# A change to a kernel

A Trainium2 kernel in raw Bass. Each change is traced through the code before it is run; then its result is given, and at the end why.

## The inputs

From the reference program:

~~~python
kernel_name = 'mk_gnn_preln_d4_gnn_r32_db1a64'
~~~

The reference program's inputs, by name, type and shape:

~~~text
x: float32 [3125, 256]
src: int32 [53125]
dst: int32 [53125]
edge_attr_3: float32 [53125, 3]
edge_type_3: int32 [53125]
edge_weight: float32 [53125]
node_type_4: int32 [3125]
L0_gnn_W: float32 [256, 256]
L0_gnn_b: float32 [256]
L0_gnn_W1: float32 [256, 256]
L0_gnn_b1: float32 [256]
L0_gnn_W2: float32 [256, 256]
L0_gnn_b2: float32 [256]
L1_gnn_W: float32 [256, 256]
L1_gnn_b: float32 [256]
L2_gnn_W_Q: float32 [3, 4, 8, 32, 32]
L2_gnn_W_K: float32 [3, 4, 8, 32, 32]
L2_gnn_W_V: float32 [3, 4, 8, 32, 32]
L2_gnn_W_E: float32 [3, 3, 8, 32, 32]
L2_gnn_mu: float32 [3, 8, 3]
L2_gnn_Wo: float32 [3, 256, 256]
L2_gnn_bo: float32 [3, 256]
L2_gnn_ln1_g: float32 [3, 256]
L2_gnn_ln1_b: float32 [3, 256]
L2_gnn_ln2_g: float32 [3, 256]
L2_gnn_ln2_b: float32 [3, 256]
L2_gnn_w1: float32 [3, 256, 1024]
L2_gnn_b1: float32 [3, 1024]
L2_gnn_w2: float32 [3, 1024, 256]
L2_gnn_b2: float32 [3, 256]
L2_gnn_out_g: float32 [256]
L2_gnn_out_b: float32 [256]
L3_gnn_W: float32 [256, 256]
L3_gnn_a_src: float32 [8, 32]
L3_gnn_a_dst: float32 [8, 32]
L3_gnn_edge_W: float32 [256, 3]
L3_gnn_edge_b: float32 [256]
L3_gnn_bias: float32 [256]
~~~

## The kernel

This version passes the check below. Parts that the changes do not touch are left out, as marked.

~~~python
import concourse.bass as bass
from concourse import mybir
from contextlib import ExitStack
F32 = mybir.dt.float32
I32 = mybir.dt.int32
ALU = mybir.AluOpType
ACT = mybir.ActivationFunctionType
AX = mybir.AxisListType
P = 128
N = 3125
NB = 25
NP = NB * P
D = 256
# ... lines 14 to 18 left out
T = 418
ER = P * T
EF = 8
SF = 4
PAIR = 2 * P
NPR = (E + NB * (PAIR - 1)) // PAIR
GP = 4
GT = 2 * GP
NG = NPR // GP
S = 3
NT = 2 * NPR
# ... lines 30 to 33 left out
assert NPR % (2 * GP) == 0 and NG % S == 1 and NB % U == 0 and T % 22 == 0
def wait(eng, sem, value):
    if isinstance(value, int) and value <= 0:
        return
    eng.wait_ge(sem, value)
    if not isinstance(value, int):
        eng.nop(nofuse=True)
def at(tensor, index):
    if isinstance(index, int):
        return tensor[:, index, :]
    return tensor[:, bass.ds(index, 1), :].rearrange("p a b -> p (a b)")
def spread(ap, axis, count):
    shape = list(ap.shape)
    shape.insert(axis, count)
    return ap.unsqueeze(axis).broadcast_to(shape)
def load_blocks(nc, engine, c, o, first, count):
    _, blocks = nc.values_load_multi_w_load_instructions(
        c.block_i[0:1, o, bass.ds(first + GP, count)], engines=[engine], min_val=0, max_val=NB - 1,
        skip_runtime_bounds_check_because="the table of blocks holds none above NB - 1")
    return blocks
class Stage:
# ... lines 55 to 66 left out
    def sb(self, name, shape, dt=F32):
        return self.stack.enter_context(self.nc.sbuf_tensor(f"{self.name}_{name}", shape, dt))
    def ps(self, name, shape, dt=F32):
        return self.stack.enter_context(self.nc.psum_tensor(f"{self.name}_{name}", shape, dt))
    def sem(self, name):
        self.sems.append(self.stack.enter_context(self.nc.semaphore(f"{self.name}_{name}")))
        return self.sems[-1]
    def block(self):
        return self.stack.enter_context(self.nc.Block())
def constants(nc, c):
    with Stage(nc, "const") as st:
        filled, counted, made = st.sem("filled"), st.sem("counted"), st.sem("made")
        count_i, turns_i = st.sb("count_i", [P, P], I32), st.sb("turns_i", [P, NPR], I32)
        edge_i = st.sb("edge_i", [P, T], I32)
# ... lines 81 to 102 left out
def load_edges(nc, c, a):
    with Stage(nc, "edges") as st:
        ints = [st.sb(f"int{k}", [P, T], I32) for k in range(3)]
# ... lines 106 to 109 left out
        cleared, landed, packed, counted, summed, stored = (
            st.sem(x) for x in ("cleared", "landed", "packed", "counted", "summed", "stored"))
# ... lines 112 to 115 left out
        def _(sp):
            sp.wait_ge(cleared, 1)
            for to, source, w in ((ints[0], a["src"], 1), (ints[1], a["dst"], 1), (ints[2], a["edge_type_3"], 1),
# ... lines 119 to 121 left out
                rows = flat[0:whole * T * w].rearrange("(p t) -> p t", t=T * w)
                rest = flat[whole * T * w:E * w].rearrange("(p t) -> p t", p=1)
                sp.dma_start(to[0:cut, :], rows[0:cut, :]).then_inc(landed, 16)
                sp.dma_start(to[cut:whole, :], rows[cut:whole, :]).then_inc(landed, 16)
# ... lines 126 to 158 left out
def count_pairs(st, c, dve, then):
    size, size_i, nothing = st.sb("size", [P, 2, NB]), st.sb("size_i", [P, 2, NB], I32), st.sb("nil", [P, NB])
# ... lines 161 to 168 left out
def pair_tables(st, c):
# ... lines 170 to 172 left out
    done, tables_ready = st.sem("done"), st.sem("tables_ready")
# ... lines 174 to 196 left out
def fetch_pairs(nc, sp, c, landed):
    K = 8
    with sp.Fori(0, NPR // K) as i:
        _, starts = nc.values_load_multi_w_load_instructions(
            c.start_i[0:1, bass.ds(i * K, K)], engines=[mybir.EngineType.SP], min_val=0, max_val=E,
            skip_runtime_bounds_check_because="the table of starts holds none above E")
        for k in range(K):
            sp.dma_start(c.meta[:, bass.ds((i * K + k) * 2, 2), :].rearrange("p k f -> p (k f)"),
                         c.edge_rows[bass.ds(starts[k], PAIR), :].rearrange("(p k) f -> p (k f)", k=2)
                         ).then_inc(landed, 16)
def rank_sources(nc, c):
    with Stage(nc, "rank") as st:
        key, key_i = st.sb("key", [P, T]), st.sb("key_i", [P, T], I32)
# ... lines 210 to 213 left out
        done, held_ready, above_ready = st.sem("done"), st.sem("held_ready"), st.sem("above_ready")
# ... lines 215 to 252 left out
def scatter_sources(nc, c):
    B = T // 22
    C = 11
    with Stage(nc, "scatter") as st:
        place = [st.sb(f"place{h}", [P, B], I32) for h in range(2)]
        rows = [st.sb(f"rows{h}", [P, B, SF]) for h in range(2)]
        high_i, high, low = st.sb("high_i", [P, 2, T], I32), st.sb("high", [P, 2, T]), st.sb("low", [P, 2, T])
        lows = [st.sb(f"lows{h}", [P, 2, C, P]) for h in range(2)]
        highs = [st.sb(f"highs{h}", [P, 2, C, NB]) for h in range(2)]
        blank = st.sb("blank", [P, NT * SF])
        sums = [st.ps(f"sums{o}", [P, NB]) for o in range(2)]
        degree, seen = st.sb("degree", [P, 2, NB]), st.sb("seen", [P, 2, NB])
        copied, made, blanked = st.sem("copied"), st.sem("made"), st.sem("blanked")
        stored = [st.sem(f"stored{h}") for h in range(2)]
        split, marked, hot, used, summed = (st.sem(x) for x in ("split", "marked", "hot", "used", "summed"))
        safe, rooted, landed = st.sem("safe"), st.sem("rooted"), st.sem("landed")
# ... lines 269 to 279 left out
        def _(pool):
            def scatter(i, h):
# ... lines 282 to 284 left out
                pool.tensor_copy(place[h][:, :], c.place[:, bass.ds(col, B)])
                pool.tensor_copy(rows[h][:, :, :], c.by_source[:, bass.ds(col, B), :]).then_inc(copied, 1)
                wait(pool, copied, i * 2 + h + 1)
                for k in range(B):
                    pool.indirect_dma_start(c.source_rows, bass.IndirectOffsetOnAxis(ap=place[h][:, k:k + 1], axis=0),
                                            rows[h][:, k, :], None).then_inc(stored[h], 16)
# ... lines 291 to 293 left out
            with pool.Fori(1, T // (2 * B)) as i:
# ... lines 295 to 299 left out
        def _(dve):
# ... lines 301 to 313 left out
            with dve.Fori(0, T // (2 * C)) as i:
                for h in range(2):
                    g = i * 2 + h
                    tiles = bass.ds(g * C, C)
# ... lines 318 to 341 left out
        def _(pe):
            for o in (SRC, DST):
                pe.matmul(sums[o][:, :], c.zeros[:, :], c.zeros[:, :NB], start=True, stop=False).then_inc(used, 1)
            with pe.Fori(0, T // (2 * C)) as i:
# ... lines 346 to 355 left out
def load_pairs(nc, c):
    with Stage(nc, "meta") as st:
        rows = st.sb("rows", [P, NT, SF])
        landed, done, shifted = st.sem("landed"), st.sem("done"), st.sem("shifted")
        key = [st.sb(f"key{o}", [P, NT]) for o in range(2)]
        index, edge = st.sb("index", [P, NT]), st.sb("edge", [P, NT])
        other = [st.ps(f"other{k}", [P, NT]) for k in range(2)]
        block = st.block()
        @block.sync
        def _(sp):
            sp.dma_start(rows[:, :, :].rearrange("p (j k) f -> p j (k f)", k=2),
# ... lines 367 to 369 left out
        def _(dve):
# ... lines 371 to 375 left out
            for o, source in ((DST, c.meta), (SRC, rows)):
# ... lines 377 to 382 left out
                then(dve.tensor_scalar(index[:, :], source[:, :, 0], float(NP - 1), None, ALU.min))
                then(dve.tensor_copy(c.index[:, o, :], index[:, :]))
                if o == DST:
                    then(dve.scalar_tensor_tensor(c.typed_index[:, :], c.meta[:, :, 2], float(NP), index[:, :],
                                                  ALU.mult, ALU.add))
            dve.tensor_copy(c.weight[:, :], rows[:, :, 2])
# ... lines 389 to 397 left out
def normalize(nc, c, name, source, target, relu=False, gain=None, bias=None, add_to=None):
    with Stage(nc, name) as st:
# ... lines 400 to 402 left out
        done, safe, rooted, counted = st.sem("done"), st.sem("safe"), st.sem("rooted"), st.sem("counted")
        centered, gained, biased, ended = (st.sem(x) for x in ("centered", "gained", "biased", "ended"))
        block = st.block()
        @block.vector
        def _(dve):
# ... lines 408 to 412 left out
            with dve.Fori(0, NB // U) as i:
# ... lines 414 to 427 left out
            with dve.Fori(0, NB // U) as i:
# ... lines 429 to 431 left out
                for s in range(U):
                    t = i * U + s
                    dve.tensor_scalar(scaled[s][:, :] if own else at(target, t), at(source, t),
                                      mean[:, bass.ds(t, 1)], gap[:, bass.ds(t, 1)], ALU.subtract,
# ... lines 436 to 457 left out
def each_block(eng, body):
    with eng.Fori(0, NB // 2) as i:
# ... lines 460 to 462 left out
def copy_blocks(block, source, here, here_ready, flipped):
    @block.gpsimd
    def _(pool):
# ... lines 466 to 471 left out
        with pool.Fori(1, NB // 2) as i:
# ... lines 473 to 475 left out
def linear(nc, c, name, source, weights, columns, finish, after=None):
    with Stage(nc, name) as st:
        here, here_ready = [st.sb(f"here{s}", [P, D]) for s in range(2)], st.sem("here_ready")
# ... lines 479 to 481 left out
        flipped, turned_ready, product_ready, product_free = (
            st.sem(x) for x in ("flipped", "turned_ready", "product_ready", "product_free"))
        stored = st.sem("stored")
# ... lines 485 to 487 left out
        def _(pe):
# ... lines 489 to 502 left out
            with pe.Fori(0, NB // 2) as i:
# ... lines 504 to 509 left out
        def _(act):
# ... lines 511 to 517 left out
            with act.Fori(1, NB // 2) as i:
# ... lines 519 to 521 left out
        @block.vector
        def _(dve):
            def end(t, s):
                wait(dve, product_ready, t + 1)
                finish(dve, t, s, product[s]).then_inc(product_free, 1)
            each_block(dve, end)
        if after is not None:
            @block.sync
            def _(sp):
                sp.wait_ge(product_free, NB + 2)
                after(sp, stored)
def two_layers(nc, c, name, source, w1, b1, chunks, func, w2, finish):
    with Stage(nc, name) as st:
        here, here_ready = [st.sb(f"here{s}", [P, D]) for s in range(2)], st.sem("here_ready")
        turned = [st.sb(f"turned{s}", [P, 2, P]) for s in range(2)]
        hidden = [st.sb(f"hidden{s}", [P, chunks, P]) for s in range(2)]
        flips = st.ps("flips", [P, 2, P])
        before = [st.ps(f"before{s}", [P, chunks, P]) for s in range(2)]
        product = [st.ps(f"product{s}", [P, D]) for s in range(2)]
        flipped, turned_ready, before_ready, hidden_ready, product_ready, product_free = (
            st.sem(x) for x in ("flipped", "turned_ready", "before_ready", "hidden_ready", "product_ready",
                                "product_free"))
        block = st.block()
        copy_blocks(block, source, here, here_ready, flipped)
        @block.tensor
        def _(pe):
            def flip(t, s):
                wait(pe, here_ready, t + 1)
                wait(pe, turned_ready, t + 1)
                for k in range(2):
                    last = pe.transpose(flips[:, k, :], here[s][:, k * P:(k + 1) * P], c.ident[:, :])
                last.then_inc(flipped, 1)
            def up(t, s):
                wait(pe, turned_ready, t + 2)
                for j in range(chunks):
                    for k in range(2):
                        last = pe.matmul(before[s][:, j, :], w1[:, k, j * P:(j + 1) * P], turned[s][:, k, :],
                                         start=k == 0, stop=k == 1)
                last.then_inc(before_ready, 1)
            def down(t, s):
                wait(pe, hidden_ready, t + 1)
                wait(pe, product_free, t + 1)
                for j in range(chunks):
                    last = pe.matmul(product[s][:, :], hidden[s][:, j, :], w2[:, j, :], start=j == 0,
                                     stop=j == chunks - 1)
                last.then_inc(product_ready, 1)
            pe.sem_inc(product_free, 2)
            pe.sem_inc(turned_ready, 1)
            flip(0, 0)
            up(0, 0)
            with pe.Fori(0, NB // 2) as i:
                flip(i * 2 + 1, 1)
                up(i * 2 + 1, 1)
                down(i * 2, 0)
                flip(i * 2 + 2, 0)
                up(i * 2 + 2, 0)
                down(i * 2 + 1, 1)
            down(NB - 1, 0)
        @block.scalar
        def _(act):
            def turn(t, s):
                wait(act, flipped, t + 1)
                act.activation(turned[s][:, :, :], flips[:, :, :], ACT.Copy).then_inc(turned_ready, 1)
            def through(t, s):
                wait(act, before_ready, t + 1)
                for j in range(chunks):
                    last = act.activation(hidden[s][:, j, :], before[s][:, j, :], func, bias=b1[:, j:j + 1])
                last.then_inc(hidden_ready, 1)
            turn(0, 0)
            with act.Fori(0, NB // 2) as i:
                turn(i * 2 + 1, 1)
                through(i * 2, 0)
                turn(i * 2 + 2, 0)
                through(i * 2 + 1, 1)
            through(NB - 1, 0)
        @block.vector
        def _(dve):
            def end(t, s):
                wait(dve, product_ready, t + 1)
                finish(dve, t, s, product[s]).then_inc(product_free, 1)
            each_block(dve, end)
def gather_sum(nc, c, name, o, table, target, weighted):
    with Stage(nc, name) as st:
        index = [st.sb(f"index{h}", [P, GT], I32) for h in range(2)]
# ... lines 606 to 612 stand in the diff
        @block.gpsimd
        def _(pool):
# ... lines 615 to 629 stand in the diff
            def hots(n, h):
                for u in range(GT):
                    t = n * GT + u
                    if weighted:
                        last = dve.tensor_scalar(hot[h][:, u, :], c.count[:, :], c.local[:, o, bass.ds(t, 1)],
                                                 c.weight[:, bass.ds(t, 1)], ALU.is_equal, ALU.mult)
                    else:
                        last = dve.tensor_scalar(hot[h][:, u, :], c.count[:, :], c.local[:, o, bass.ds(t, 1)],
                                                 None, ALU.is_equal)
                last.then_inc(hot_ready, 1)
            def adds(n):
                blocks = load_blocks(nc, mybir.EngineType.DVE, c, o, n * GP, GP)
                for q in range(GP):
                    wait(dve, sums_ready, n * GP + q + 1 + 2 * GP)
                    wait(dve, sums_free, n * GP + q + 2)
                    to = at(target, blocks[q])[:, 0:D]
                    dve.tensor_tensor(to, to, sums[q % 2][:, :], ALU.add).then_inc(sums_free, 1)
            hots(0, 0)
            with dve.Fori(0, NG // 2 - 1) as i:
                hots(i * 2 + 1, 1)
                adds(i * 2)
                hots(i * 2 + 2, 0)
                adds(i * 2 + 1)
            hots(NG - 1, 1)
            adds(NG - 2)
            adds(NG - 1)
        @block.tensor
        def _(pe):
            pe.sem_inc(sums_ready, 2 * GP)
            with pe.Fori(0, NG // 2) as i:
# ... lines 660 to 667 stand in the diff
                                             start=k == 0, stop=k == 1)
                        last.then_inc(sums_ready, 1)
def fetch(nc, name, copies):
    with Stage(nc, name) as st:
        landed = st.sem("landed")
        block = st.block()
        @block.sync
        def _(sp):
            for to, source in copies:
                sp.dma_start(to, source).then_inc(landed, 16)
            sp.wait_ge(landed, 16 * len(copies))
def attend(nc, c, name, table, width, values, typed, encode=None):
    index_of = c.typed_index if typed else c.index[:, DST, :]
    with Stage(nc, name) as st:
        index = [st.sb(f"index{s}", [P, GT], I32) for s in range(S)]
        rows = [st.sb(f"rows{s}", [P, GT, width]) for s in range(S)]
        hot = [st.sb(f"hot{s}", [P, GT, P]) for s in range(S)]
        fresh = [st.sb(f"fresh{s}", [P, GT, H]) for s in range(S)]
        turned = [st.sb(f"turned{s}", [P, GT, P]) for s in range(S)]
        score = [st.sb(f"score{s}", [P, GT, H]) for s in range(S)]
        prods = [st.sb(f"prods{k}", [P, 2, D]) for k in range(2)]
        weighted = [st.sb(f"weighted{q}", [P, 2, VC]) for q in range(GP)]
        flat, run = st.sb("flat", [GT * H, 2, P]), st.sb("run", [GT * H, P])
        reach = st.sb("reach", [P, GT, H + 1])
        missing, raised, highest = st.sb("missing", [P, GT]), st.sb("raised", [P, GT, H]), st.sb("highest", [P, GP, H])
        before, shrink = st.sb("before", [P, H]), st.sb("shrink", [P, H])
        below, prob = st.sb("below", [P, GT, H]), st.sb("prob", [P, GT, H])
        flips = st.ps("flips", [P, GT // 2, P])
        held = GP if typed else 2
        query = [st.ps(f"query{k}", [P, 2, D]) for k in range(held)]
        small = st.ps("small", [P, 512])
        sums = [st.ps(f"sums{k}", [P, VC]) for k in range(2)]
        flat_ps = small[0:GT * H, 0:2 * P].rearrange("p (a e) -> p a e", a=2)
        back_ps = small[:, 256:256 + GT * H].rearrange("p (u h) -> p u h", h=H)
        tops_ps = small[:, 320:320 + GT * (H + 1)].rearrange("p (u h) -> p u h", h=H + 1)
        top_ps = small[:, 392:392 + GT * H].rearrange("p (u h) -> p u h", h=H)
        if not typed:
            fields = st.sb("fields", [P, GT * EF])
            fields_t = st.sb("fields_t", [GT * EF, P])
            code = [st.sb(f"code{k}", [P, 2, D]) for k in range(2)]
            ends = st.sb("ends", [P, GT, H])
            extra, code_ps = st.ps("extra", [P, P + GT * H]), st.ps("code_ps", [P, 2, D])
            fields_ps = extra[0:GT * EF, 0:P]
            ends_ps = extra[:, P:P + GT * H].rearrange("p (u h) -> p u h", h=H)
            fields_ready, fields_flipped, fields_turned, coded, code_ready, ends_ready = (
                st.sem(x) for x in ("fields_ready", "fields_flipped", "fields_turned", "coded", "code_ready",
                                    "ends_ready"))
        landed = [st.sem(f"landed{s}") for s in range(S)]
        (copied, hot_ready, flipped, turned_ready, query_ready, multiplied, score_ready, flat_ready,
         flat_copied, run_ready, back_ready, reach_ready, tops_ready, topped, top_ready, below_ready, prob_ready,
         weighted_ready, sums_ready, added, step) = (
            st.sem(x) for x in ("copied", "hot_ready", "flipped", "turned_ready", "query_ready",
                                "multiplied", "score_ready", "flat_ready", "flat_copied", "run_ready", "back_ready",
                                "reach_ready", "tops_ready", "topped", "top_ready", "below_ready", "prob_ready",
                                "weighted_ready", "sums_ready", "added", "step"))
        block = st.block()
        def two(q):
            return slice(2 * q, 2 * q + 2)
        def pipelined(eng, begin, body):
            begin()
            body(0, 0, 0, 2)
            with eng.Fori(0, (NG - S - 1) // S) as i:
                for k in range(1, S + 1):
                    body(i * S + k, k % S, i + k // S, 2)
            for n in range(NG - S, NG):
                body(n, n % S, n // S, min(NG - 1 - n, 2))
        def after(n, s, i):
            return n + 1, (s + 1) % S, i + (s + 1) // S
        @block.gpsimd
        def _(pool):
            def gather(n, s):
                wait(pool, weighted_ready, (n - (S - 1)) * GP)
                pool.tensor_copy(index[s][:, :], index_of[:, bass.ds(n * GT, GT)]).then_inc(copied, 1)
                wait(pool, copied, n + 1)
                for u in range(GT):
                    pool.indirect_dma_start(rows[s][:, u, :], None, table,
                                            bass.IndirectOffsetOnAxis(ap=index[s][:, u:u + 1], axis=0)
                                            ).then_inc(landed[s], 16)
            for n in range(S):
                gather(n, n)
            with pool.Fori(1, NG // S) as i:
                for s in range(S):
                    gather(i * S + s, s)
            for n in range(NG // S * S, NG):
                gather(n, n % S)
            for s in range(S):
                pool.wait_ge(landed[s], 16 * GT * len(range(s, NG, S)))
        @block.vector
        def _(dve):
            def hots(n, s):
                dve.tensor_tensor(hot[s][:, :, :], spread(c.count[:, :], 1, GT),
                                  spread(c.local[:, DST, bass.ds(n * GT, GT)], 2, P), ALU.is_equal)
                dve.tensor_copy(fresh[s][:, :, :], spread(c.fresh[:, bass.ds(n * GT, GT)], 2, H)
                                ).then_inc(hot_ready, 1)
            def product(n, s, i, q):
# ... lines 763 to 765 left out
                if typed:
                    dve.tensor_tensor(prods[q % 2][:, :, :], query[q % held][:, :, :], rows[s][:, two(q), 0:D],
                                      ALU.mult).then_inc(multiplied, 1)
                else:
# ... lines 770 to 772 left out
                    if q == GP - 1:
                        dve.tensor_tensor(ends[:, :, :], ends_ps, rows[s][:, :, VC:VC + H], ALU.add
# ... lines 775 to 790 left out
            def add(n, q, b):
                wait(dve, sums_ready, n * GP + q + 1)
# ... lines 793 to 798 left out
            def keep(n):
                wait(dve, back_ready, n + 1)
                flags = c.last[:, bass.ds(n * GT, GT)]
# ... lines 802 to 811 left out
            def body(n, s, i, more):
# ... lines 813 to 859 left out
                for q in range(GP):
                    dve.tensor_tensor(
                        weighted[q][:, :, :].rearrange("p k (h d) -> p k h d", h=H),
                        rows[s][:, two(q), values:values + VC].rearrange("p k (h d) -> p k h d", h=H),
# ... lines 864 to 882 left out
        def _(act):
# ... lines 884 to 895 left out
            def turn_fields(n):
                if not typed:
                    act.activation(fields[:, :], c.meta[:, bass.ds(n * GT, GT), :].rearrange("p u f -> p (u f)"),
# ... lines 899 to 929 left out
        def _(pe):
            def flip(n, s, half):
                if half == 0:
                    wait(pe, hot_ready, n + 1)
# ... lines 934 to 964 left out
            def total(n, s, q):
# ... lines 966 to 970 left out
                last.then_inc(sums_ready, 1)
# ... lines 972 to 1031 left out
def layer0(nc, c, a):
    with Stage(nc, "L0") as st:
# ... lines 1034 to 1040 left out
        def scale(dve, t, s, product):
            return dve.tensor_scalar(at(c.q, t)[:, 0:D], product[:, :], c.dinv[:, SRC, bass.ds(t, 1)] if not
# ... lines 1043 to 1046 left out
        with Stage(nc, "L0o") as so:
            part, mid = so.sb("part", [P, 2, D]), so.sem("mid")
# ... lines 1049 to 1056 left out
def degree_scale(nc, c, name, o, bias, residual):
    with Stage(nc, name) as st:
        done = st.sem("done")
# ... lines 1060 to 1073 left out
def layer1(nc, c, a):
    with Stage(nc, "L1") as st:
# ... lines 1076 to 1078 left out
        def scale(dve, t, s, product):
            return dve.tensor_scalar(at(c.q, t)[:, 0:D], product[:, :], c.dinv[:, DST, bass.ds(t, 1)] if not
# ... lines 1081 to 1084 left out
def queries_keys_values(nc, c, a, layer, mask):
    types, kinds = a["L2_gnn_W_Q"].shape[1], a["L2_gnn_W_E"].shape[1]
    table = c.kv_rows.rearrange("(y n) w -> n y w", y=kinds)
    parts = 2 + kinds
    with Stage(nc, f"qkv{layer}") as st:
        weights = st.sb("weights", [P, H, parts, HD])
        with Stage(nc, f"fold{layer}") as sf:
# ... lines 1092 to 1094 left out
            landed, scaled, flipped, turned, folded_ready = (
                sf.sem(x) for x in ("landed", "scaled", "flipped", "turned", "folded_ready"))
# ... lines 1097 to 1145 left out
        here_ready, flipped, turned_ready, product_ready, rows_ready, values_ready, ones_ready = (
            st.sem(x) for x in ("here_ready", "flipped", "turned_ready", "product_ready", "rows_ready",
                                "values_ready", "ones_ready"))
        stored = [st.sem(f"stored{s}") for s in range(2)]
        puts = 1 + kinds
        block = st.block()
        def lagged(eng, early, late):
# ... lines 1153 to 1156 left out
            with eng.Fori(2, NB // 2) as i:
# ... lines 1158 to 1170 left out
        def _(dve):
            def part(t, s):
                wait(dve, flipped, t - 1)
                for y in range(types):
                    factor = mask[:, y, bass.ds(t, 1)] if not isinstance(t, int) else mask[:, y, t:t + 1]
# ... lines 1176 to 1228 left out
        def _(sp):
            def put(t, s, i):
                nodes = bass.ds(t * P, P)
                wait(sp, values_ready, t + 1)
                wait(sp, rows_ready, t + 1)
                sp.dma_start(table[nodes, :, 0:D], key_rows[s][:, :, :]).then_inc(stored[s], 16)
                for y in range(kinds):
                    sp.dma_start(c.kv_rows[bass.ds(t * P + y * NP, P), D:D + VC], value_rows[s][:, :]
# ... lines 1237 to 1240 left out
def divide(nc, c, name, floor, finish):
    with Stage(nc, name) as st:
        total = st.sb("total", [P, NB * H])
        done = st.sem("done")
# ... lines 1245 to 1264 left out
def node_masks(nc, c, a, mask):
    with Stage(nc, "types") as st:
        kind_i, kind = st.sb("kind_i", [P, NB], I32), st.sb("kind", [P, NB])
        cleared, landed, made = st.sem("cleared"), st.sem("landed"), st.sem("made")
# ... lines 1269 to 1283 left out
def park(nc, c, name, back):
    with Stage(nc, name) as st:
        moved = st.sem("moved")
# ... lines 1287 to 1292 left out
def layer2(nc, c, a):
    with Stage(nc, "L2") as st:
# ... lines 1295 to 1300 left out
        for l in range(layers):
# ... lines 1302 to 1304 left out
            with Stage(nc, f"L2w{l}") as sw:
                wo, rows = sw.sb("wo", [P, 2, D]), sw.sb("rows", [P, 6, D])
                w1, w2, b1 = sw.sb("w1", [P, 2, 4 * D]), sw.sb("w2", [P, 8, D]), sw.sb("b1", [P, 8])
                part = sw.sb("part", [P, 2, D])
                fetch(nc, f"L2f{l}", [(wo[:, :, :], matrix(a["L2_gnn_Wo"][l])),
# ... lines 1310 to 1312 left out
                      [(rows[:, k, :], row(a[f"L2_gnn_{name}"][l], D)) for k, name in
                       enumerate(("bo", "ln1_g", "ln1_b", "b2", "ln2_g", "ln2_b"))])
                linear(nc, c, f"L2o{l}", c.q, wo, D, add_product(c, rows[:, 0, :], part, sw.sem("mid0")))
                normalize(nc, c, f"L2x{l}", c.h, c.h, gain=rows[:, 1, :], bias=rows[:, 2, :])
                two_layers(nc, c, f"L2m{l}", c.h, w1, b1, 8, ACT.Gelu, w2,
                           add_product(c, rows[:, 3, :], part, sw.sem("mid1")))
                normalize(nc, c, f"L2y{l}", c.h, c.h, gain=rows[:, 4, :], bias=rows[:, 5, :])
        park(nc, c, "L2q", True)
        rows = st.sb("rows", [P, 2, D])
        fetch(nc, "L2g", [(rows[:, 0, :], row(a["L2_gnn_out_g"], D)), (rows[:, 1, :], row(a["L2_gnn_out_b"], D))])
        normalize(nc, c, "L2z", c.h, c.h, gain=rows[:, 0, :], bias=rows[:, 1, :], add_to=c.x)
def layer3(nc, c, a):
    c.q = c.h
    with Stage(nc, "L3") as st:
        w, ends = st.sb("w", [P, 2, D]), st.sb("ends", [P, 2, D])
        part, mid = st.sb("part", [P, 2, 2, D]), st.sem("mid")
# ... lines 1329 to 1347 left out
        def store(sp, stored):
            rows = c.feature_rows.rearrange("(b p) d -> p b d", p=P)
            sp.dma_start(rows[:, :, 0:VC], c.acc[:, :, :]).then_inc(stored, 16)
            sp.dma_start(rows[:, :, VC:VC + H], c.top[:, :, :]).then_inc(stored, 16)
            sp.wait_ge(stored, 32)
        linear(nc, c, "L3p", c.h, w, D, end, after=store)
    with Stage(nc, "L3e") as st:
        encode = st.sb("encode", [GT * EF, GT, D])
        with Stage(nc, "L3c") as so:
            cleared, landed = so.sem("cleared"), so.sem("landed")
# ... lines 1358 to 1378 left out
def program(nc, a, out):
    c = Buffers()
    with ExitStack() as ctx:
        def sb(name, shape, dt=F32):
            return ctx.enter_context(nc.sbuf_tensor(name, shape, dt))
# ... lines 1384 to 1386 left out
        c.block, c.block_i = sb("block", [P, 2, NPR]), sb("block_i", [P, 2, NPR + 3 * GP], I32)
        c.local, c.index = sb("local", [P, 2, NT]), sb("index", [P, 2, NT], I32)
        c.weight, c.typed_index = sb("weight", [P, NT]), sb("typed_index", [P, NT], I32)
        c.last, c.fresh = sb("last", [P, NT]), sb("fresh", [P, NT])
        c.meta = sb("meta", [P, NT, EF])
        c.edge_rows = nc.dram_tensor("edge_rows", [ER, EF], F32, kind="Internal").ap()
        c.source_rows = nc.dram_tensor("source_rows", [NPR * PAIR + ER - E, SF], F32, kind="Internal").ap()
        c.kv_rows = nc.dram_tensor("kv_rows", [3 * NP, D + VC], F32, kind="Internal").ap()
        c.feature_rows = nc.dram_tensor("feature_rows", [NP, VC + H], F32, kind="Internal").ap()
        c.parked = nc.dram_tensor("parked", [NP, D], F32, kind="Internal").ap()
        c.rows256 = nc.dram_tensor("rows256", [NP, D], F32, kind="Internal").ap()
        with ExitStack() as prep:
# ... lines 1399 to 1404 left out
            c.start_i, c.before = psb("start_i", [P, NPR], I32), psb("before", [P, 2, NB + 1])
            c.place, c.by_source = psb("place", [P, T], I32), psb("by_source", [P, T, SF])
# ... lines 1407 to 1420 left out
def load_nodes(nc, c, x):
    with Stage(nc, "load") as st:
        cleared, landed = st.sem("cleared"), st.sem("landed")
# ... lines 1424 to 1434 left out
def store_nodes(nc, c, out):
    with Stage(nc, "store") as st:
        stored = st.sem("stored")
# ... lines 1438 to 1444 left out
def kernel(**inputs):
# ... lines 1446 to 1450 left out
    for name, value in inputs.items():
# ... lines 1452 to 1458 left out
        if name == "node_type_4":
# ... lines 1460 to 1462 left out
            a["node_type_4_rest"] = nc.dram_tensor("rest_in", rest.shape, I32, kind="ExternalInput").ap()
# ... lines 1464 to 1469 left out
~~~

## The check

Each version is built for the chip and then run in the instruction-level simulator with its race detector on. The run must end, and the outputs must be finite and agree with the reference within bounds. A version can fail by a data race, a semaphore race, a deadlock, NaN or inf, wrong values, a read of memory that it has not written, or a refusal by the build. The simulator fills memory that was never written with NaN and refuses most reads of bytes that still belong to an earlier tile. The race detector takes semaphore waits and drains, with what follows from them, as order. Queue order serves between TensorE's matmuls and transposes, except in the row-tile case below; on another engine it does not order a compute instruction's write after an earlier compute instruction's read, whatever the distance. It also counts as data races, when nothing orders them, two engines on one PSUM bank and 32-partition quadrant, reads included; two matmuls from different row tiles of one tiling mode into one bank and quadrant; and two Pool instructions in which different Q7 cores both read or both write the same 16 partitions, the cores being counted from each operand's start partition. A wait on an engine's compute instruction covers its earlier compute instructions. Most reads of SBUF or PSUM bytes last written under another tensor's name are refused, padding included.

## Change 1, to the kernel above

~~~diff
--- before.py
+++ after.py
@@ -606,7 +606,7 @@
         rows = [st.sb(f"rows{h}", [P, GT, D]) for h in range(2)]
         hot = [st.sb(f"hot{h}", [P, GT, P]) for h in range(2)]
         sums = [st.ps(f"sums{s}", [P, D]) for s in range(2)]
-        landed = [st.sem(f"landed{h}") for h in range(2)]
+        landed = [[st.sem(f"landed{h}_{q}") for q in range(GP)] for h in range(2)]
         copied, hot_ready, sums_ready, sums_free = (
             st.sem(x) for x in ("copied", "hot_ready", "sums_ready", "sums_free"))
         block = st.block()
@@ -615,15 +615,18 @@
             with pool.Fori(0, NG // 2) as i:
                 for h in range(2):
                     n = i * 2 + h
-                    wait(pool, sums_ready, n * GP + GP)
+                    wait(pool, sums_ready, n * GP + 1)
                     pool.tensor_copy(index[h][:, :], c.index[:, o, bass.ds(n * GT, GT)]).then_inc(copied, 1)
                     wait(pool, copied, n + 1)
                     for u in range(GT):
+                        if u and u % 2 == 0:
+                            wait(pool, sums_ready, n * GP + u // 2 + 1)
                         pool.indirect_dma_start(rows[h][:, u, :], None, table,
                                                 bass.IndirectOffsetOnAxis(ap=index[h][:, u:u + 1], axis=0)
-                                                ).then_inc(landed[h], 16)
+                                                ).then_inc(landed[h][u // 2], 16)
             for h in range(2):
-                pool.wait_ge(landed[h], 16 * NT // 2)
+                for q in range(GP):
+                    pool.wait_ge(landed[h][q], 16 * NG)
         @block.vector
         def _(dve):
             dve.memset(target[:, :, :], 0.0).then_inc(sums_free, 2)
@@ -660,8 +663,8 @@
                 for h in range(2):
                     n = i * 2 + h
                     wait(pe, hot_ready, n + 1)
-                    wait(pe, landed[h], i * (16 * GT) + 16 * GT)
                     for q in range(GP):
+                        wait(pe, landed[h][q], i * 32 + 32)
                         wait(pe, sums_free, n * GP + q + 1)
                         for k in range(2):
                             last = pe.matmul(sums[q % 2][:, :], hot[h][:, 2 * q + k, :], rows[h][:, 2 * q + k, :],
~~~

### Trace

1. The diff, hunk by hunk.
   - Hunk 1: `landed` in `gather_sum` changes from two semaphores (one per half `h`) to a 2 x 4 grid `landed[h][q]`, one per pair of rows.
   - Hunk 2, the Pool loop: the wait ahead of the `index[h]` copy drops from `n * GP + GP` to `n * GP + 1`. A wait on `sums_ready` is added before u = 2, 4, 6. The increment goes to `landed[h][u // 2]`, and the closing waits become `16 * NG` on each of eight semaphores.
   - Hunk 3, the PE loop: the single `landed[h]` wait becomes `landed[h][q] >= i * 32 + 32` inside the q loop.
   - No buffer, bank or shape changes.

2. Constants: GP = 4 and GT = 8. `NT = 2 * NPR` and `NG = NPR // GP`, and the assertion `NPR % (2 * GP) == 0` makes NG even. The `Fori(0, NG // 2)` loop with two halves therefore visits every group.

3. Do the totals add up? Each `landed[h][q]` receives two DMAs of 16 per visit and NG/2 visits, so 16 * NG, which is exactly what the last Pool wait asks. On PE, trip i = 0 waits 32, trip 1 waits 64, and the last trip i = NG/2 - 1 waits 16 * NG. The counts agree.

4. Can a later group's increments satisfy an earlier wait on `landed[h][q]`? Group n + 2 adds to it only after `sums_ready >= (n + 2) * 4 + q + 1`. The counter starts at 8 through `pe.sem_inc(sums_ready, 2 * GP)`, so this means 4n + q + 1 pairs done. Pair q of group n is then complete, and PE passed its wait for that pair before issuing it. Only one visit is in flight per semaphore, and both of its DMAs are required in full. The Trainium skill's DMA page warns against a partial count on a shared semaphore; here the wait is for the complete sum of the two, so the warning is met.

5. Are the rows safe? The write to `rows[h][:, u, :]` for u = 2q and 2q + 1 in group n needs the matmuls of pair q in group n - 2.
   - For q = 0 the wait is n * 4 + 1, so done >= 4(n - 2) + 1.
   - For q = 1, 2, 3 the added lines wait n * 4 + 2, 3 and 4, so done reaches 4(n - 2) + q + 1.
   - The increment sits on the k = 1 matmul, and TensorE matmuls complete in program order, so k = 0 is covered too.
   
   Row slots are reused only after their pair has been consumed.

6. First trips for deadlock: n = 0 waits 1 to 4 and n = 1 waits 5 to 8, all met by the initial 8. At n = 2, Pool waits 9, which needs pair 0 of group 0. PE reaches it after `hot_ready` 1, `landed[0][0]` 32 and `sums_free` 1, and the memset gave `sums_free` 2. DVE runs `hots(0, 0)`, `hots(1, 1)`, `adds(0)`, and frees the banks as before. Pool has issued all of group 1 by then. No cycle appears, in the middle trips or at the end, where Pool waits only for DMAs already issued.

7. Is `sums_ready` still monotone and singly produced? Only PE increments it, with the 8 first. DVE waits `n * GP + q + 1 + 2 * GP` as before. The new Pool thresholds are intermediate values of the same ordered stream, so no semaphore race follows. Six extra semaphores go through `st.sem`, into the same `self.sems` list as the others. The skill's overview gives 256 per core, and nothing printed approaches that.

8. The other tile that Pool overwrites is `index[h]`. The moved wait stands before `pool.tensor_copy(index[h][:, :], ...)`, which rewrites all eight columns at once. Their readers are the eight indirect DMAs of group n - 2, each through `index[h][:, u:u + 1]`. Are all eight known to be finished when the copy starts?
   - Before the change, done >= 4(n - 1) meant all four pairs of group n - 2 had multiplied. PE had waited for the whole of `landed[h]`, so all eight DMAs had landed.
   - After it, n = 2 waits only for 9: pair 0 of group 0. PE has then waited for `landed[0][0]` only. The DMAs for u = 2..7 have increments on `landed[0][1]` to `landed[0][3]`, which nothing on this path has waited for.
   - The finer waits `n * GP + u // 2 + 1` come after the copy, too late for it.

9. Does some other line cover those index reads? In group n - 1 the last Pool wait is (n - 1) * 4 + 4, which is done >= 4(n - 2): all of group n - 3, not n - 2. For n = 2 it is 8, the initial value. For a middle n = 20, group 19's last wait proves groups through 17, while the copy needs DMAs of group 18; the first wait proves only pair 0 of it. The steady state has the same hole.

10. Could `wait(pool, copied, n + 1)` of group n - 1 close it? It proves that Pool's copy for n - 1, and Pool's earlier engine work, are complete. If the index read counted wholly as Pool engine work at issue, this would order it. The DMA page has Q7 cores generate descriptors, and names the completion semaphore as the ordering a kernel author has. The read belongs to a DMA whose completion is signalled on `landed`, and a Pool copy's completion does not prove that DMA finished. The skill does not say exactly when an index column is consumed, so some doubt remains. On the reading that the DMA holds its operands until it completes, columns 2..7 are read and rewritten with no order.

11. Weighing: row reuse, counts, liveness and semaphores hold. The remaining fault is the early whole-tile rewrite of `index[h]` from group 2 on, unordered with the indirect DMAs of pairs 1 to 3 of group n - 2. A detector that judges by ordering rather than timing should meet it at the first such copy. The forecast is a data race on `index[0]`. A pass remains possible only if index reads are charged to Pool at issue and so covered by `copied`.

Verdict before the run: it fails with a data race (chance of passing: 29 in 100).

### Result

The version failed with a data race.

~~~text
RaceCondition: Single-core race (core 0)
WRITE(L0s_index0) without proper synchronization with prior op READ(L0s_index0) that updates L0s_landed0_1 to 16, but this WRITE only waited on L0s_landed0_1 >= 0.
Prior Instruction I-1853 :  PL DMACopy out=[dt.float32@L0s_rows0_set+512:[[2048, 128], [1, 256]]] in=[dt.float32@rows256_set:[[256, 3200], [1, 256]], dt.int32@L0s_index0_set+2:[[8, 128], [1, 1]], R[Pool_last_index_1851]] queue=qPoolDynamic mode=Copy oob_is_err=True cce_op=AluOpType.bypass single_packet=False ant_dge_precooked=False  update:S[L0s_landed0_1]+=16
Current Instruction I-1830 :  PL TensorCopy out=[dt.int32@L0s_index0_set:[[8, 128], [1, 8]]] in=[dt.int32@index_set:R[Pool_tmp_1835][[928, 128], [1, 8]]]  update:S[L0s_copied]++1
~~~

## Trying a fix

Step 8 found this: the TensorCopy into `index0` is unordered with a DMA that reads column 2 and raises `landed0_1` to 16, of which the copy counted 0. The copy must await `landed[h][1]` to `landed[h][3]`; restoring `n * GP + GP` would make the per-pair waits redundant.

~~~diff
--- before.py
+++ after.py
@@ -617,4 +617,6 @@
                     n = i * 2 + h
                     wait(pool, sums_ready, n * GP + 1)
+                    for q in range(1, GP):
+                        wait(pool, landed[h][q], i * 32)
                     pool.tensor_copy(index[h][:, :], c.index[:, o, bass.ds(n * GT, GT)]).then_inc(copied, 1)
                     wait(pool, copied, n + 1)
~~~

At trip i, `landed[h][q]` has received exactly `i * 32` from earlier visits, so the wait proves both index reads of each earlier pair; pair 0 follows from `sums_ready`. Later increments are issued after the wait, and the awaited DMAs are already issued, so neither a semaphore race nor a deadlock should arise. The remaining risks are the run-time wait for zero on the first trip and another fault hidden behind this one; both look small. Chance of passing: 90 in 100.

The patched version passed the check.

The run confirms that waiting for the earlier DMAs of pairs 1 to 3 orders the copy, and that the wait for zero on the first trip passes; it was not run on a chip. The patch cures the fault and keeps the per-pair reuse of `rows`. It is stricter than change 1 in one place, ahead of the copy: pairs 0 to 2 of group n are gathered only after the later pairs of group n - 2 have landed.

## Why change 1 failed

The deciding rule of the check, borne out by the message, is that an indirect DMA's index read ends only at its completion; the DMA page of the Trainium skill names the completion semaphore as the order available. Before the change, `n * GP + GP` protected the copy, since PE had waited for the whole `landed[h]` total.

The trace in hindsight. The forecast was right, and steps 8 and 9 decided it. Recounted: group 19's last wait is 80, less 8 is 72, groups 0 to 17; the copy for n = 20 waits 81, one pair of group 18. The row waits of step 5 and the totals of step 3 hold, and the patched version leaves them as they are. Step 10's open doubt, whether index reads count as Pool work covered by `copied`, is settled for the checker: they belong to the DMA and end with its increment. For the chip it stays open.

To carry over. When a wait is split so that parts of a buffer are released sooner, list every other buffer the old wait protected; a small index tile rewritten whole still needs all the DMAs that read it to have completed.
